# A change to a kernel

A Trainium2 kernel in Tile. Each change is traced through the code before it is run; then its result is given, and at the end why.

## The inputs

From the reference program:

~~~python
kernel_name = 'mk_adaln_d1_jaxref_r4_47b42b'
~~~

The reference program's inputs, by name, type and shape:

~~~text
L0_attn_input_: float32 [4, 512, 512]
L0_attn_in_proj_w: float32 [3136, 512]
L0_attn_conv1d_weight: float32 [2048, 1, 4]
L0_attn_conv1d_bias: float32 [2048]
L0_attn_z_bias: float32 [1024]
L0_attn_D: float32 [64]
L0_attn_out_proj_w: float32 [512, 1024]
L0_ffn_weight: float32 [512, 512]
L0_ffn_bias: float32 [512]
L0_c: float32 [4, 512]
L0_wmod: float32 [512, 3072]
~~~

## The kernel

This version passes the check below.

~~~python
from contextlib import ExitStack
from functools import partial
import numpy as np
import concourse.bass as bass
import concourse.tile as tile
from concourse import mybir
from concourse._compat import with_exitstack
from concourse.masks import make_identity
F32 = mybir.dt.float32
AF = mybir.ActivationFunctionType
ALU = mybir.AluOpType
AX = mybir.AxisListType
PSUM = bass.MemoryType.PSUM
P = 128
B, L, DM = 4, 512, 512
DI, NS, NG, NH = 1024, 64, 8, 64
HD = DI // NH
HPG = NH // NG
KS = 4
NCONV = DI + 2 * NG * NS
PROJ = NCONV + DI + NH
CH = 128
T = 256
NHALF = B * L // T
HPB = L // T
NK = DM // P
NKI = DI // P
EPS = 1e-5
SERIES = [1.0 / k for k in range(17, 1, -2)]
@with_exitstack
def adaln_mamba_block(
    ctx: ExitStack,
    tc: tile.TileContext,
    x: bass.AP,
    w_inT: bass.AP,
    conv_w: bass.AP,
    conv_b: bass.AP,
    z_b: bass.AP,
    d_skip: bass.AP,
    w_outT: bass.AP,
    ffn_w: bass.AP,
    ffn_b: bass.AP,
    cT: bass.AP,
    w_mod: bass.AP,
    out: bass.AP,
):
    nc = tc.nc
    mm = nc.tensor.matmul
    def bc(ap, n):
        return ap.unsqueeze(2).to_broadcast([ap.shape[0], ap.shape[1], n])
    def bc_mid(ap, n):
        return ap.unsqueeze(1).to_broadcast([ap.shape[0], n, ap.shape[1]])
    keep = ctx.enter_context(tc.tile_pool(name="keep", bufs=1))
    dram = ctx.enter_context(tc.tile_pool(name="dram", bufs=1, space=bass.MemoryType.DRAM))
    ps = ctx.enter_context(tc.tile_pool(name="ps", bufs=5, space=PSUM))
    wk = ctx.enter_context(tc.tile_pool(name="wk", bufs=2))
    xs_of = {}
    def load_x(h, queue=nc.sync):
        tiles = []
        for j in range(2):
            xt = wk.tile([P, DM], F32, tag="xa", name=f"x_{h}_{j}", bufs=3)
            queue.dma_start(xt, x[h * T + j * CH : h * T + (j + 1) * CH, :])
            tiles.append(xt)
        xs_of[h] = tiles
    ct = keep.tile([P, NK, B], F32, name="ct")
    nc.sync.dma_start(ct, cT)
    load_x(0, nc.scalar)
    ident = keep.tile([P, P], F32, name="ident")
    make_identity(nc, ident)
    ones = keep.tile([P, P], F32, name="ones")
    nc.gpsimd.memset(ones, 1.0)
    upto = keep.tile([P, P], F32, name="upto")
    nc.gpsimd.affine_select(
        out=upto, in_=ones, compare_op=ALU.is_ge, fill=0.0, base=0,
        pattern=[[1, P]], channel_multiplier=-1,
    )
    mhalf = keep.tile([P, 2], F32, name="mhalf")
    nc.gpsimd.memset(mhalf, -0.5)
    NXP = 4
    xpads = []
    for i in range(NXP):
        xp = keep.tile([P, 2, 2 * HPG * 2 * HD], F32, name=f"xpad{i}")
        nc.gpsimd.memset(xp, 0.0)
        xpads.append(xp)
    NE = 4
    decays = []
    for i in range(NE):
        et = keep.tile([P, HPG, CH], F32, name=f"decay{i}")
        nc.gpsimd.memset(et[CH // 2 :, :, 0 : CH // 2], 0.0)
        decays.append(et)
    win = keep.tile([P, NK, PROJ], F32, name="win")
    wout = keep.tile([P, NKI, DM], F32, name="wout")
    bwT = keep.tile([P, NK, DM], F32, name="bwT")
    modT = keep.tile([P, 4, NK, B], F32, name="modT")
    gate_d = dram.tile([B, 3, DM], F32, name="gate_d")
    sums_d = dram.tile([NHALF, 2, NH, CH], F32, name="sums_d")
    e_d = dram.tile([NHALF, 2, NH, CH], F32, name="e_d")
    r_d = dram.tile([NHALF, NH, 2, CH], F32, name="r_d")
    w_in_v = w_inT.rearrange("(k p) e -> p k e", p=P)
    def load_win(lo, hi, after=None):
        d = nc.sync.dma_start(win[:, :, lo:hi], w_in_v[:, :, lo:hi])
        if after is not None:
            tc.add_manual_dep(
                d.ins, after, mybir.DependencyInfo(mybir.DependencyClass.Sync, mybir.DependencyReason.DATA)
            )
    wm_v = w_mod.rearrange("(k p) e -> p k e", p=P)
    wms = {}
    def load_wm(t6, tiles):
        for k in range(NK):
            wms[t6, k] = tiles[k]
            last = nc.sync.dma_start(tiles[k], wm_v[:, k, t6 * DM : (t6 + 1) * DM])
        return last.ins.name
    def wm_tiles(t6, tag, bufs):
        return [wk.tile([P, DM], F32, tag=tag, name=f"wm{t6}_{k}", bufs=bufs) for k in range(NK)]
    wm1 = load_wm(1, wm_tiles(1, "z", 6))
    wm0 = load_wm(0, wm_tiles(0, "xs", 4))
    load_win(NCONV + DI, PROJ, wm1)
    load_win(DI, DI + NS * NG // 2, wm1)
    cw = keep.tile([P, NCONV // P, KS], F32, name="cw")
    nc.sync.dma_start(cw, conv_w)
    cb = keep.tile([P, NCONV // P], F32, name="cb")
    nc.sync.dma_start(cb, conv_b)
    zb = keep.tile([P, NKI], F32, name="zb")
    nc.sync.dma_start(zb, z_b)
    dsk = keep.tile([P, 1], F32, name="dsk")
    for c in range(2):
        nc.sync.dma_start(dsk[c * NH : (c + 1) * NH, :], d_skip.unsqueeze(1))
    load_win(DI + NS * NG, NCONV - NS * NG // 2, wm0)
    load_win(0, DI // 2)
    load_win(NCONV, NCONV + DI // 2)
    load_win(DI + NS * NG // 2, DI + NS * NG)
    load_win(NCONV - NS * NG // 2, NCONV)
    load_wm(2, [wout[:, k] for k in range(NK)])
    load_win(DI // 2, DI)
    load_wm(5, [wout[:, NK + k] for k in range(NK)])
    load_win(NCONV + DI // 2, NCONV + DI)
    sc = keep.tile([P, NK, 32], F32, name="sc")
    nc.vector.memset(sc, 0.0)
    ch = keep.tile([P, NK, B], F32, name="ch")
    th0 = keep.tile([P, NK, B], F32, name="th0")
    nc.vector.tensor_scalar(ch, ct, 0.5, None, ALU.mult)
    nc.scalar.activation(th0, ch, AF.Tanh)
    nc.vector.scalar_tensor_tensor(sc[:, :, 0:B], th0, 1.0, ch, ALU.add, ALU.mult)
    sel = keep.tile([P, B], F32, name="sel")
    nc.vector.tensor_add(sel, ident[:, 0:B], ident[:, 32 : 32 + B])
    for k in range(2, NK):
        nc.vector.tensor_add(sel, sel, ident[:, 32 * k : 32 * k + B])
    def scale_small():
        for v in (cw, cb, zb):
            nc.vector.tensor_scalar(v, v, 0.5, None, ALU.mult)
    def first_cols(t6, slot):
        pg = ps.tile([P, DM], F32, tag="mm", name=f"pg{t6}")
        for k in range(NK):
            mm(pg[32 * k : 32 * k + 32, :], sc[:, k, :], wms[t6, k], start=True, stop=True)
        row = wk.tile([P, DM], F32, tag="h2", name=f"row{t6}")
        nc.vector.tensor_copy(row, pg)
        pm = ps.tile([P, NK, B], F32, tag="mm", name=f"pm{t6}")
        for dt in range(NK):
            mm(pm[:, dt, :], row[:, dt * P : (dt + 1) * P], sel, start=True, stop=True)
        nc.vector.tensor_scalar(modT[:, slot], pm, 1.0 if t6 in (1, 4) else 0.0, None, ALU.add)
    def mod_row(t6):
        pg = ps.tile([B, DM], F32, tag="mm", name=f"pg{t6}")
        for k in range(NK):
            mm(pg, sc[:, k, 0:B], wms[t6, k], start=(k == 0), stop=(k == NK - 1))
        return pg
    def mod_cols(t6, slot):
        pg = mod_row(t6)
        row = wk.tile([B, DM], F32, tag="h2", name=f"row{t6}")
        nc.vector.tensor_scalar(row, pg, 1.0 if t6 in (1, 4) else 0.0, None, ALU.add)
        pm = ps.tile([P, NK, B], F32, tag="mm", name=f"pm{t6}")
        for dt in range(NK):
            nc.tensor.transpose(pm[:, dt, :], row[:, dt * P : (dt + 1) * P], ident[:B, :B])
        nc.vector.tensor_copy(modT[:, slot], pm)
    def gate_row(t6, res):
        pg = mod_row(t6)
        g = wk.tile([B, DM], F32, tag="t", name=f"g{t6}", bufs=1)
        sg = wk.tile([B, DM], F32, tag="h2", name=f"sg{t6}")
        ab = wk.tile([B, DM], F32, tag="h2", name=f"ab{t6}")
        nc.vector.tensor_copy(g, pg)
        nc.vector.tensor_scalar(sg, g, 0.0, 2.0, ALU.is_ge, ALU.mult)
        nc.vector.scalar_tensor_tensor(ab, g, -1.0, g, ALU.mult, ALU.max)
        nc.vector.tensor_scalar(ab, ab, 0.25, None, ALU.max)
        nc.vector.scalar_tensor_tensor(res, sg, -1.0, ab, ALU.add, ALU.mult)
    def gates_out():
        grow = wk.tile([B, 3, DM], F32, tag="gates", name="grow", bufs=1)
        brow = wk.tile([B, DM], F32, tag="th", name="brow")
        nc.sync.dma_start(brow, ffn_b.partition_broadcast(B))
        gate_row(2, grow[:, 0, :])
        gate_row(5, grow[:, 1, :])
        nc.vector.tensor_mul(grow[:, 2, :], grow[:, 1, :], brow)
        nc.sync.dma_start(gate_d, grow)
    def late_mod():
        load_wm(4, [bwT[:, k] for k in range(NK)])
        mod_cols(4, 3)
        load_wm(3, [bwT[:, k] for k in range(NK)])
        mod_cols(3, 2)
    def load_wout():
        nc.sync.dma_start(wout, w_outT.rearrange("(k p) e -> p k e", p=P))
    sws = {}
    def signs(o):
        fw = wk.tile([P, DM], F32, tag="h2", name=f"fw{o}")
        nc.sync.dma_start(fw, ffn_w[o * P : (o + 1) * P, :])
        alpha = wk.tile([P, 1], F32, tag="rs1", name=f"alpha{o}")
        nc.vector.tensor_reduce(alpha, fw, AX.X, ALU.add, apply_absolute_value=True)
        nc.vector.tensor_scalar(alpha, alpha, 1.0 / DM, None, ALU.mult)
        sw = wk.tile([P, DM], F32, tag="CB"[o % 2], name=f"sw{o}", bufs=3)
        nc.vector.tensor_scalar(sw, fw, 0.0, 2.0, ALU.is_ge, ALU.mult)
        nc.vector.tensor_scalar(sw, sw, -1.0, alpha, ALU.add, ALU.mult)
        nc.vector.tensor_sub(sw, sw, fw)
        nc.vector.tensor_add(sw, sw, fw)
        sws[o] = sw
    def turned_signs(h, o):
        sw = sws.pop(o)
        pt = ps.tile([P, NK, P], F32, tag="mm", name=f"pbw{o}")
        for i in range(NK):
            nc.tensor.transpose(pt[:, i, :], sw[:, i * P : (i + 1) * P], ident)
        nc.scalar.copy(bwT[:, :, o * P : (o + 1) * P], pt)
    def layer_norm(tiles, name, into=None):
        n = len(tiles)
        st = wk.tile([P, n, 6], F32, tag=f"st{n}", name=f"st_{name}")
        mv = wk.tile([P, n, 2], F32, tag=f"mv{n}", name=f"mv_{name}")
        rs = wk.tile([P, n], F32, tag=f"rs{n}", name=f"rs_{name}")
        for j, t in enumerate(tiles):
            nc.vector.bn_stats(st[:, j, :], t)
            nc.vector.bn_aggr(mv[:, j, :], st[:, j, :])
        nc.vector.tensor_scalar(rs, mv[:, :, 1], EPS, None, ALU.add)
        nc.gpsimd.tensor_tensor(rs, rs, mhalf[:, :n], ALU.pow)
        for j, t in enumerate(tiles):
            nc.vector.tensor_scalar(
                into[j], t, mv[:, j, 0:1], rs[:, j : j + 1], ALU.subtract, ALU.mult
            )
    H = [dict(B={}, C={}, xt={}, xs={}, bt={}, z={}) for _ in range(NHALF)]
    def f_norm(h):
        H[h]["xn"] = xs_of.pop(h)
        layer_norm(H[h]["xn"], f"a{h}", H[h]["xn"])
    def f_hT(h):
        b = h // HPB
        hT = wk.tile([P, NK, KS - 1 + T], F32, tag="hT", name=f"hT_{h}")
        if h % HPB == 0:
            nc.gpsimd.memset(hT[:, :, 0 : KS - 1], 0.0)
        else:
            nc.gpsimd.tensor_copy(hT[:, :, 0 : KS - 1], H[h - 1]["hT"][:, :, T:])
        for d2 in range(NK // 2):
            pt = ps.tile([P, 2, T], F32, tag="mm", name=f"phT_{h}_{d2}")
            for q in range(2):
                dt = 2 * d2 + q
                for j in range(2):
                    nc.tensor.transpose(
                        pt[:, q, j * CH : (j + 1) * CH], H[h]["xn"][j][:, dt * P : (dt + 1) * P], ident
                    )
            for q in range(2):
                dt = 2 * d2 + q
                nc.scalar.activation(
                    hT[:, dt, KS - 1 :], pt[:, q, :], AF.Identity,
                    bias=modT[:, 0, dt, b : b + 1], scale=modT[:, 1, dt, b : b + 1],
                )
        H[h]["hT"] = hT
    def f_dt(h):
        hT = H[h]["hT"]
        def small(tag, bufs=1):
            return wk.tile([P, CH], F32, tag=tag, name=f"{tag}_{h}", bufs=bufs)
        pa = ps.tile([P, CH], F32, tag="mm", name=f"pa_{h}")
        for k in range(NK):
            for c in range(2):
                mm(pa[c * NH : (c + 1) * NH, :], win[:, k, NCONV + DI :],
                   hT[:, k, KS - 1 + c * CH : KS - 1 + (c + 1) * CH], start=(k == 0), stop=(k == NK - 1))
        u, r, q, dt, relu = (small(n) for n in ("du", "dr", "dq", "da", "dl"))
        nc.vector.tensor_scalar(relu, pa, 0.0, None, ALU.max)
        nc.scalar.activation(u, pa, AF.Abs)
        nc.scalar.activation(u, u, AF.Exp, scale=-1.0)
        nc.vector.tensor_scalar(r, u, 2.0, None, ALU.add)
        nc.vector.reciprocal(r, r)
        nc.vector.tensor_mul(u, u, r)
        nc.vector.tensor_mul(q, u, u)
        nc.vector.tensor_scalar(dt, q, SERIES[0], None, ALU.mult)
        for cf in SERIES[1:]:
            nc.vector.scalar_tensor_tensor(dt, dt, cf, q, ALU.add, ALU.mult)
        nc.vector.scalar_tensor_tensor(dt, dt, 1.0, u, ALU.add, ALU.mult)
        nc.vector.scalar_tensor_tensor(dt, dt, 2.0, relu, ALU.mult, ALU.add)
        up = relu
        nc.vector.tensor_tensor_scan(up, ones, dt, 0.0, ALU.mult, ALU.add)
        sh = small("sh", 2)
        nc.vector.tensor_scalar(sh, up, up[:, CH // 2 - 1 : CH // 2], None, ALU.subtract)
        nc.sync.dma_start(sums_d[h].rearrange("c h s -> (c h) s"), sh)
        es = small("es", 2)
        nc.scalar.activation(es, up, AF.Exp, scale=-1.0)
        nc.sync.dma_start(e_d[h].rearrange("c h s -> (c h) s"), es)
        ntot = wk.tile([P, 1], F32, tag="ntot", name=f"ntot_{h}", bufs=1)
        nc.vector.tensor_scalar(ntot, up[:, CH - 1 : CH], -1.0, None, ALU.mult)
        ed = u
        nc.scalar.activation(ed, up, AF.Exp, bias=ntot)
        dg = q
        nc.vector.tensor_scalar(dg, ident, es[:, CH - 1 : CH], None, ALU.mult)
        nc.vector.reciprocal(r, dt)
        nc.vector.tensor_scalar(r, r, dsk, None, ALU.mult)
        for c in range(2):
            nc.sync.dma_start(r_d[h, :, c, :], r[c * NH : (c + 1) * NH, :])
        H[h].update(turn=(sh, ed, dg))
    def f_turned_sums(h):
        sh, ed, dg = H[h].pop("turn")
        pn = ps.tile([P, 2 * P + NH], F32, tag="mm", name=f"pn_{h}")
        nc.tensor.transpose(pn[:, 0:P], sh, ident)
        nc.tensor.transpose(pn[:, P : 2 * P], ed, ident)
        for r in range(2):
            mm(pn[r * NS : (r + 1) * NS, 2 * P :], ones[:, 0:NS],
               dg.rearrange("p (j r h) -> p j r h", r=2, h=HPG)[:, :, r, :], start=True, stop=True)
        st = wk.tile([P, 2 * P + NH], F32, tag="st", name=f"st_{h}")
        nc.scalar.copy(st, pn)
        H[h].update(
            st=st[:, 0:P], ed=st[:, P : 2 * P], dec=st[:, 2 * P :].rearrange("p (j h) -> p j h", h=HPG)
        )
    def proj(pm, h, col, lo):
        for k in range(NK):
            last = mm(pm, win[:, k, col : col + P], H[h]["hT"][:, k, lo:], start=(k == 0), stop=(k == NK - 1))
        return last.ins
    def conv_pair(h, t0, name, dst=None):
        u = wk.tile([P, 2, T], F32, tag="u", name=f"u_{name}_{h}", bufs=4)
        for j in range(2):
            t = t0 + j
            pm = ps.tile([P, KS - 1 + T], F32, tag="mm", name=f"pp_{name}{j}_{h}")
            H[h]["last"] = proj(pm, h, t * P, 0)
            nc.scalar.activation(
                u[:, j, :], pm[:, KS - 1 :], AF.Identity, bias=cb[:, t : t + 1], scale=cw[:, t, KS - 1 : KS]
            )
            for k in range(KS - 1):
                nc.vector.scalar_tensor_tensor(
                    u[:, j, :], pm[:, k : k + T], cw[:, t, k : k + 1], u[:, j, :], ALU.mult, ALU.add
                )
        th = wk.tile([P, 2, T], F32, tag="th", name=f"th_{name}_{h}")
        nc.scalar.activation(th, u, AF.Tanh)
        nc.vector.scalar_tensor_tensor(u if dst is None else dst, th, 1.0, u, ALU.add, ALU.mult)
        return u
    def to_tokens(src, name):
        pt = ps.tile([P, 2, 2, P], F32, tag="mm", name=f"pt_{name}")
        for c in range(2):
            for j in range(2):
                nc.tensor.transpose(pt[:, c, j, :], src[:, j, c * CH : (c + 1) * CH], ident)
        return pt
    def f_B(h, q):
        t = wk.tile([P, 2, T], F32, tag="B", name=f"B_{h}_{q}", bufs=3)
        conv_pair(h, DI // P + 2 * q, f"B{q}", t)
        H[h]["B"][q] = t
    def f_C(h, q):
        t = wk.tile([P, 2, T], F32, tag="C", name=f"C_{h}_{q}", bufs=3)
        conv_pair(h, (DI + NG * NS) // P + 2 * q, f"C{q}", t)
        H[h]["C"][q] = t
    def f_Bt(h, q):
        pt = to_tokens(H[h]["B"][q], f"bt_{h}_{q}")
        dst = wk.tile([P, 2, 2, P], F32, tag="bt", name=f"bt_{h}_{q}", bufs=3)
        nc.scalar.copy(dst, pt)
        H[h]["bt"][q] = dst
    def f_x(h, j):
        H[h]["xc", j] = conv_pair(h, 2 * j, f"x{j}")
    def f_xt(h, j):
        xc = H[h].pop(("xc", j))
        pt = to_tokens(xc, f"xt_{h}_{j}")
        xp = xpads[(4 * h + j) % NXP]
        nc.scalar.copy(
            xp.rearrange("p c (i q e) -> p (c i) q e", q=4, e=HD)[:, :, 0:4:3, :],
            pt.rearrange("p c j (i q e) -> p (c j i) q e", q=2, e=HD),
        )
        H[h]["xt"][j] = xp
        rr = wk.tile([P, 2, T], F32, tag="rr", name=f"rr_{h}_{j}")
        for r in range(2):
            lo = (2 * j + r) * HPG
            nc.sync.dma_start(
                rr[:, r, :],
                r_d[h, lo : lo + HPG].rearrange("h c s -> h (c s)").unsqueeze(1).to_broadcast([HPG, HD, T]),
            )
        xs = wk.tile([P, 2, T], F32, tag="xs", name=f"xs_{h}_{j}", bufs=4)
        nc.gpsimd.tensor_tensor(xs, xc, rr, ALU.mult)
        H[h]["xs"][j] = xs
    def f_z(h, j):
        pm = ps.tile([P, 2, T], F32, tag="mm", name=f"pp_z{j}_{h}")
        for q in range(2):
            H[h]["last"] = proj(pm[:, q, :], h, NCONV + (2 * j + q) * P, KS - 1)
        u = wk.tile([P, 2, T], F32, tag="u", name=f"uz_{h}_{j}", bufs=4)
        for q in range(2):
            nc.scalar.activation(
                u[:, q, :], pm[:, q, :], AF.Identity, bias=zb[:, 2 * j + q : 2 * j + q + 1], scale=0.5
            )
        th = wk.tile([P, 2, T], F32, tag="th", name=f"thz_{h}_{j}")
        nc.scalar.activation(th, u, AF.Tanh)
        z = wk.tile([P, 2, T], F32, tag="z", name=f"z_{h}_{j}", bufs=6)
        nc.vector.scalar_tensor_tensor(z, th, 1.0, u, ALU.add, ALU.mult)
        H[h]["z"][j] = z
    NP = NG // 2
    HPP = 2 * HPG
    states = {}
    U0, U1, G = {}, {}, {}
    n_decay = [0]
    def is_first(h, c):
        return h % HPB == 0 and c == 0
    def stage0(h, c, gp):
        n = f"{h}_{c}_{gp}"
        ets = []
        for r in range(2):
            et = decays[n_decay[0] % NE]
            n_decay[0] += 1
            lo = (2 * gp + r) * HPG
            src = sums_d[h, c, lo : lo + HPG, :]
            mid_z = CH // 2
            nc.sync.dma_start(
                et[0:mid_z].rearrange("p h s -> p (h s)"),
                src.rearrange("h s -> (h s)").partition_broadcast(mid_z),
            )
            nc.sync.dma_start(et[mid_z:, :, mid_z:], src[:, mid_z:].partition_broadcast(mid_z))
            ets.append(et)
        e = None
        if not is_first(h, c):
            e = wk.tile([P, 2, CH], F32, tag="e", name=f"e_{n}")
            for r in range(2):
                lo = (2 * gp + r) * HPG
                nc.sync.dma_start(
                    e[:, r, :],
                    e_d[h, c, lo : lo + HPG, :].unsqueeze(1).to_broadcast([HPG, HD, CH]),
                )
        U0[h, c, gp] = (ets, e)
    def glued(products):
        first = products[0]()
        with tc.issue_after(first.ins), tc.high_priority(offset=1000):
            for product in products[1:]:
                product()
    def by_rows(gy, slot, h, c, gp, stationary):
        return [
            partial(
                mm, gy[:, r, slot, :], stationary[part],
                H[h]["C"][gp // 2][part, gp % 2, c * CH : (c + 1) * CH], start=True, stop=True,
            )
            for r, part in enumerate((slice(0, NS), slice(NS, P)))
        ]
    def burst(old, new):
        gy = ps.tile([P, 2, 4, CH], F32, tag="gy", bufs=1, name="gy_" + "_".join(map(str, old or new)))
        products = []
        if old is not None:
            h, c, gp = old
            k = (h % HPB) * 2 + c
            if k > 0:
                products += by_rows(gy, 1, h, c, gp, states[h // HPB, k][:, gp, :])
                G[old, 1] = gy
        if new is not None:
            h, c, gp = new
            products += by_rows(gy, 0, h, c, gp, H[h]["B"][gp // 2][:, gp % 2, c * CH : (c + 1) * CH])
            G[new, 0] = gy
        glued(products)
    def stage1(h, c, gp):
        n = f"{h}_{c}_{gp}"
        ets, e = U0.pop((h, c, gp))
        gm = wk.tile([P, 2, CH], F32, tag="gm", name=f"gm_{n}", bufs=3)
        nc.vector.tensor_mul(gm, G.pop(((h, c, gp), 0))[:, :, 0, :], bc_mid(upto, 2))
        hd0 = c * NH + gp * HPP
        for r in range(2):
            for i in range(HPG):
                hd = hd0 + r * HPG + i
                nc.scalar.activation(
                    ets[r][:, i, :], ets[r][:, i, :], AF.Exp, bias=H[h]["st"][:, hd : hd + 1], scale=-1.0
                )
            nc.vector.scalar_tensor_tensor(
                ets[r], ets[r], 1.0, bc_mid(gm[:, r, :], HPG), ALU.min, ALU.mult
            )
        U1[h, c, gp] = (ets, e)
    def stage2(h, c, gp):
        n = f"{h}_{c}_{gp}"
        k = (h % HPB) * 2 + c
        b = h // HPB
        ets, e = U1.pop((h, c, gp))
        hd0 = c * NH + gp * HPP
        xp = H[h]["xt"][gp][:, c, :]
        xg = xp.rearrange("p (j q e) -> p j q e", q=4, e=HD)[:, :, 0:4:3, :]
        def by_head(v):
            return v.rearrange("p (j q) -> p j q", q=2).unsqueeze(3).to_broadcast([P, HPG, 2, HD])
        py = ps.tile([P, 2, CH], F32, tag="y", bufs=1, name=f"py_{n}")
        for r in range(2):
            glued([
                partial(
                    mm, py[32 * j : 32 * j + 32, r, :],
                    xp[:, r * 2 * P + 32 * (2 * j + q) : r * 2 * P + 32 * (2 * j + q) + 32],
                    ets[r][:, 2 * j + q, :], start=(q == 0), stop=(q == 1),
                )
                for q in range(2) for j in range(HPG // 2)
            ])
        cs = slice(c * CH, (c + 1) * CH)
        zg = H[h]["z"][gp][:, :, cs]
        xs = H[h]["xs"][gp][:, :, cs]
        t = wk.tile([P, 2, CH], F32, tag="gm", name=f"yt_{n}", bufs=3)
        ew = nc.vector if h == NHALF - 1 and c == 1 else nc.gpsimd
        if k > 0:
            nc.vector.tensor_mul(t, G.pop(((h, c, gp), 1))[:, :, 1, :], e)
            nc.vector.tensor_add(t, py, t)
            ew.tensor_add(t, t, xs)
        else:
            nc.vector.tensor_add(t, py, xs)
        ew.tensor_mul(zg, t, zg)
        if k < HPB * 2 - 1:
            if gp == 0:
                states[b, k + 1] = wk.tile([P, NP, P], F32, tag="S", name=f"S_{b}_{k + 1}")
            new = states[b, k + 1][:, gp, :]
            xd = wk.tile([P, HPG, 2, HD], F32, tag="xd", name=f"xd_{n}")
            nc.gpsimd.tensor_tensor(xd, xg, by_head(H[h]["ed"][:, hd0 : hd0 + HPP]), ALU.mult)
            xd2 = xd.rearrange("p j q e -> p (j q e)")
            pst = ps.tile([P, P], F32, tag="mm", name=f"pst_{n}")
            bt = H[h]["bt"][gp // 2][:, c, gp % 2, :]
            for r in range(2):
                mm(pst[r * NS : (r + 1) * NS, :], bt[:, r * NS : (r + 1) * NS], xd2[:, r * P : (r + 1) * P],
                   start=True, stop=True)
            if k == 0:
                nc.vector.tensor_copy(new, pst)
            else:
                nc.gpsimd.tensor_tensor(
                    new.rearrange("p (h e) -> p h e", e=HD),
                    states[b, k][:, gp, :].rearrange("p (h e) -> p h e", e=HD),
                    bc(H[h]["dec"][:, c * NP + gp, :], HD), ALU.mult,
                )
                nc.vector.tensor_add(new, new, pst)
    gates = {}
    def load_gates(b):
        gt = wk.tile([P, 3, DM], F32, tag="gates", name=f"gates_{b}", bufs=1)
        nc.sync.dma_start(gt, gate_d[b].partition_broadcast(P))
        gates[b] = gt
    tails = {}
    def load_res(h, c):
        xr = wk.tile([P, DM], F32, tag="xa", name=f"xr_{h}_{c}", bufs=3)
        nc.sync.dma_start(xr, x[h * T + c * CH : h * T + (c + 1) * CH, :])
        tails[h, c] = xr
    def tail1(h, c):
        b = h // HPB
        x2 = tails[h, c]
        po = ps.tile([P, DM], F32, tag="mm", name=f"po_{h}_{c}")
        for g in range(NKI):
            mm(po, H[h]["z"][g // 2][:, g % 2, c * CH : (c + 1) * CH], wout[:, g, :],
               start=(g == 0), stop=(g == NKI - 1))
        t = wk.tile([P, DM], F32, tag="t", name=f"t_{h}_{c}", bufs=1)
        nc.vector.tensor_mul(t, po, gates[b][:, 0, :])
        nc.vector.tensor_add(x2, x2, t)
        layer_norm([x2], f"f{h}_{c}", [t])
        nc.gpsimd.tensor_add(x2, x2, gates[b][:, 2, :])
        tails[h, c] = (x2, t)
    def tail2(h, c):
        b = h // HPB
        x2, xn = tails[h, c]
        pt = ps.tile([P, NK, CH], F32, tag="mm", name=f"ph2_{h}_{c}")
        h2 = wk.tile([P, NK, CH], F32, tag="h2", name=f"h2_{h}_{c}")
        for dt in range(NK):
            nc.tensor.transpose(pt[:, dt, :], xn[:, dt * P : (dt + 1) * P], ident)
        for dt in range(NK):
            nc.scalar.activation(
                h2[:, dt, :], pt[:, dt, :], AF.Identity,
                bias=modT[:, 2, dt, b : b + 1], scale=modT[:, 3, dt, b : b + 1],
            )
        tails[h, c] = (x2, h2)
    def tail3(h, c):
        b = h // HPB
        x2, h2 = tails.pop((h, c))
        pf = ps.tile([P, DM], F32, tag="mm", name=f"pf_{h}_{c}")
        for k in range(NK):
            mm(pf, h2[:, k, :], bwT[:, k, :], start=(k == 0), stop=(k == NK - 1))
        o = wk.tile([P, DM], F32, tag="h2", name=f"o_{h}_{c}")
        nc.vector.tensor_mul(o, pf, gates[b][:, 1, :])
        nc.vector.tensor_add(o, o, x2)
        nc.sync.dma_start(out[h * T + c * CH : h * T + (c + 1) * CH, :], o)
    def behind(h, f, *args):
        with tc.issue_after(H[h]["last"]):
            f(h, *args)
    FRONT = [
        (1, load_x, ()), (2, f_norm, ()), (3, f_hT, ()), (3, f_dt, ()),
        (4, f_B, (0,)), (4, f_C, (0,)), (5, f_x, (0,)), (5, f_x, (1,)), (5, behind, (f_turned_sums,)), (5, behind, (f_Bt, 0)),
        (6, f_B, (1,)), (6, behind, (f_xt, 0)), (6, f_C, (1,)), (6, behind, (f_xt, 1)),
        (7, f_x, (2,)), (7, behind, (f_Bt, 1)), (7, f_x, (3,)),
        (8, f_z, (0,)), (8, behind, (f_xt, 2)), (8, f_z, (1,)), (8, behind, (f_xt, 3)),
        (9, f_z, (2,)), (10, f_z, (3,)),
    ]
    def first_mod(h):
        first_cols(1, 1)
        first_cols(0, 0)
        scale_small()
    FIRST = [
        (-1, first_mod, ()), (-1, f_norm, ()), (-1, f_hT, ()), (-1, f_dt, ()), (-1, f_B, (0,)), (-1, f_C, (0,)), (-1, f_x, (0,)),
        (-1, f_turned_sums, ()), (-1, f_Bt, (0,)), (-1, f_x, (1,)), (-1, behind, (f_xt, 0)),
        (-1, f_z, (0,)), (-1, behind, (f_xt, 1)),
        (0, f_B, (1,)), (0, f_C, (1,)), (0, f_z, (1,)), (0, behind, (f_Bt, 1)),
        (1, f_x, (2,)), (1, f_x, (3,)), (1, f_z, (2,)), (1, behind, (f_xt, 2)),
        (2, f_z, (3,)), (2, behind, (f_xt, 3)),
    ]
    SECOND = [
        (0, load_x, ()), (1, f_norm, ()), (2, f_hT, ()), (2, f_dt, ()), (2, f_B, (0,)), (3, f_C, (0,)), (3, f_x, (0,)),
        (4, f_x, (1,)), (4, behind, (f_turned_sums,)), (4, behind, (f_Bt, 0)),
        (5, f_B, (1,)), (5, behind, (f_xt, 0)),
    ]
    SECOND += FRONT[FRONT.index((6, f_C, (1,))) :]
    NU = 2 * NP
    steps = {}
    def at(step, f, *args):
        steps.setdefault(step, []).append((f, args))
    for h in range(NHALF):
        for step, f, args in (FIRST, SECOND)[h] if h < 2 else FRONT:
            at(max(0, h - 1) * NU + step, f, h, *args)
        if h % HPB == 0:
            at(h * NU + 3, load_gates, h // HPB)
        if h == 0:
            at(0, gates_out)
            at(1, late_mod)
            at(1, load_wout)
            for o in range(NK):
                at(o // 2, signs, o)
                at(o // 2 + 1, behind, 0, turned_signs, o)
    for h in range(NHALF):
        for c in range(2):
            end = h * NU + (c + 1) * NP
            at(end - 1, load_res, h, c)
            at(end, tail1, h, c)
            at(end + 1, tail2, h, c)
            at(end + 2, tail3, h, c)
    units = [(h, c, gp) for h in range(NHALF) for c in range(2) for gp in range(NP)]
    for step in range(-1, max(steps) + 1):
        for f, args in steps.get(step, []):
            f(*args)
        new = units[step + 2 : step + 3] if step >= 0 else units[0:2]
        if step < 0:
            for unit in new:
                burst(None, unit)
                stage0(*unit)
                stage1(*unit)
        elif step < len(units):
            if new or not is_first(*units[step][:2]):
                burst(units[step], new[0] if new else None)
            stage2(*units[step])
            for unit in new:
                stage0(*unit)
                stage1(*unit)
_OUT = ((B, L, DM), np.float32)
def kernel(
    L0_attn_input_, L0_attn_in_proj_w, L0_attn_conv1d_weight, L0_attn_conv1d_bias, L0_attn_z_bias,
    L0_attn_D, L0_attn_out_proj_w, L0_ffn_weight, L0_ffn_bias, L0_c, L0_wmod,
):
    import concourse.bacc as bacc
    from concourse.bass_utils import run_bass_kernel_spmd
    def cols(v):
        v = np.asarray(v)
        v = v.reshape(v.shape[0] // P, P, *v.shape[1:])
        return np.ascontiguousarray(v.swapaxes(0, 1))
    ins = {
        "x": np.ascontiguousarray(np.asarray(L0_attn_input_).reshape(B * L, DM)),
        "w_inT": np.ascontiguousarray(np.asarray(L0_attn_in_proj_w).T),
        "conv_w": cols(np.asarray(L0_attn_conv1d_weight).reshape(NCONV, KS)),
        "conv_b": cols(L0_attn_conv1d_bias),
        "z_b": cols(L0_attn_z_bias),
        "d_skip": np.ascontiguousarray(L0_attn_D),
        "w_outT": np.ascontiguousarray(np.asarray(L0_attn_out_proj_w).T),
        "ffn_w": np.ascontiguousarray(L0_ffn_weight),
        "ffn_b": np.ascontiguousarray(L0_ffn_bias),
        "cT": cols(np.asarray(L0_c).T),
        "w_mod": np.ascontiguousarray(L0_wmod),
    }
    nc = bacc.Bacc("TRN2", target_bir_lowering=False, num_devices=1)
    aps = [
        nc.dram_tensor(f"in_{k}", v.shape, mybir.dt.from_np(v.dtype), kind="ExternalInput").ap()
        for k, v in ins.items()
    ]
    shape, dtype = _OUT
    res = nc.dram_tensor("res", (B * L, DM), mybir.dt.from_np(np.dtype(dtype)), kind="ExternalOutput").ap()
    with tile.TileContext(nc) as tc:
        adaln_mamba_block(tc, *aps, res)
    r = run_bass_kernel_spmd(nc, [{f"in_{k}": v for k, v in ins.items()}], core_ids=[0])
    return r.results[0]["res"].reshape(shape)
~~~

## The check

Each version is built for the chip and then run in the instruction-level simulator with its race detector on. The run must end, and the outputs must be finite and agree with the reference within bounds. A version can fail by a data race, a semaphore race, a deadlock, NaN or inf, wrong values, a read of memory that it has not written, or a refusal by the build. The simulator fills memory that was never written with NaN and refuses most reads of bytes that still belong to an earlier tile. Tile gives a tile its slot at its first write; tiles of one tag take their slots in the order in which the code first writes them, while other ready work may be reordered; a deadlock over slots is found when the kernel is built.

## Change 1, to the kernel above

~~~diff
--- before.py
+++ after.py
@@ -391,21 +391,39 @@
     n_decay = [0]
     def is_first(h, c):
         return h % HPB == 0 and c == 0
-    def stage0(h, c, gp):
-        n = f"{h}_{c}_{gp}"
-        ets = []
-        for r in range(2):
-            et = decays[n_decay[0] % NE]
-            n_decay[0] += 1
+    def load_sums(h, c, gp, ets):
+        for r, et in enumerate(ets):
             lo = (2 * gp + r) * HPG
             src = sums_d[h, c, lo : lo + HPG, :]
             mid_z = CH // 2
-            nc.sync.dma_start(
-                et[0:mid_z].rearrange("p h s -> p (h s)"),
-                src.rearrange("h s -> (h s)").partition_broadcast(mid_z),
-            )
+            nc.sync.dma_start(et[0:mid_z], src.partition_broadcast(mid_z))
             nc.sync.dma_start(et[mid_z:, :, mid_z:], src[:, mid_z:].partition_broadcast(mid_z))
-            ets.append(et)
+    def exps(h, c, gp, ets):
+        hd0 = c * NH + gp * HPP
+        for r in range(2):
+            for i in range(HPG):
+                hd = hd0 + r * HPG + i
+                nc.scalar.activation(
+                    ets[r][:, i, :], ets[r][:, i, :], AF.Exp, bias=H[h]["st"][:, hd : hd + 1], scale=-1.0
+                )
+    def own_decays():
+        n_decay[0] += 2
+        return [decays[(n_decay[0] - 2 + r) % NE] for r in range(2)]
+    wfree = [
+        win[:, k, lo : lo + HPG * CH].rearrange("p (h s) -> p h s", s=CH) for lo in (DI, 0) for k in range(NK)
+    ]
+    AHEAD = {}
+    def ahead(h, c, gp, n=None):
+        ets = own_decays() if n is None else wfree[2 * n : 2 * n + 2]
+        load_sums(h, c, gp, ets)
+        exps(h, c, gp, ets)
+        AHEAD[h, c, gp] = ets
+    def stage0(h, c, gp):
+        n = f"{h}_{c}_{gp}"
+        ets = AHEAD.get((h, c, gp))
+        if ets is None:
+            ets = own_decays()
+            load_sums(h, c, gp, ets)
         e = None
         if not is_first(h, c):
             e = wk.tile([P, 2, CH], F32, tag="e", name=f"e_{n}")
@@ -448,13 +466,9 @@
         ets, e = U0.pop((h, c, gp))
         gm = wk.tile([P, 2, CH], F32, tag="gm", name=f"gm_{n}", bufs=3)
         nc.vector.tensor_mul(gm, G.pop(((h, c, gp), 0))[:, :, 0, :], bc_mid(upto, 2))
-        hd0 = c * NH + gp * HPP
+        if (h, c, gp) not in AHEAD:
+            exps(h, c, gp, ets)
         for r in range(2):
-            for i in range(HPG):
-                hd = hd0 + r * HPG + i
-                nc.scalar.activation(
-                    ets[r][:, i, :], ets[r][:, i, :], AF.Exp, bias=H[h]["st"][:, hd : hd + 1], scale=-1.0
-                )
             nc.vector.scalar_tensor_tensor(
                 ets[r], ets[r], 1.0, bc_mid(gm[:, r, :], HPG), ALU.min, ALU.mult
             )
@@ -486,8 +500,12 @@
         ew = nc.vector if h == NHALF - 1 and c == 1 else nc.gpsimd
         if k > 0:
             nc.vector.tensor_mul(t, G.pop(((h, c, gp), 1))[:, :, 1, :], e)
-            nc.vector.tensor_add(t, py, t)
-            ew.tensor_add(t, t, xs)
+            if ew is nc.vector:
+                ew.tensor_add(t, t, xs)
+                ew.tensor_add(t, py, t)
+            else:
+                nc.vector.tensor_add(t, py, t)
+                ew.tensor_add(t, t, xs)
         else:
             nc.vector.tensor_add(t, py, xs)
         ew.tensor_mul(zg, t, zg)
@@ -551,13 +569,17 @@
     def tail3(h, c):
         b = h // HPB
         x2, h2 = tails.pop((h, c))
-        pf = ps.tile([P, DM], F32, tag="mm", name=f"pf_{h}_{c}")
-        for k in range(NK):
-            mm(pf, h2[:, k, :], bwT[:, k, :], start=(k == 0), stop=(k == NK - 1))
-        o = wk.tile([P, DM], F32, tag="h2", name=f"o_{h}_{c}")
-        nc.vector.tensor_mul(o, pf, gates[b][:, 1, :])
-        nc.vector.tensor_add(o, o, x2)
-        nc.sync.dma_start(out[h * T + c * CH : h * T + (c + 1) * CH, :], o)
+        parts = 2 if (h, c) == (NHALF - 1, 1) else 1
+        n = DM // parts
+        for i in range(parts):
+            pf = ps.tile([P, n], F32, tag="mm", name=f"pf{i}_{h}_{c}")
+            cols = slice(i * n, (i + 1) * n)
+            for k in range(NK):
+                mm(pf, h2[:, k, :], bwT[:, k, cols], start=(k == 0), stop=(k == NK - 1))
+            o = wk.tile([P, n], F32, tag="h2", name=f"o{i}_{h}_{c}")
+            nc.vector.tensor_mul(o, pf, gates[b][:, 1, cols])
+            nc.vector.tensor_add(o, o, x2[:, cols])
+            nc.sync.dma_start(out[h * T + c * CH : h * T + (c + 1) * CH, cols], o)
     def behind(h, f, *args):
         with tc.issue_after(H[h]["last"]):
             f(h, *args)
@@ -609,7 +631,10 @@
             at(end - 1, load_res, h, c)
             at(end, tail1, h, c)
             at(end + 1, tail2, h, c)
-            at(end + 2, tail3, h, c)
+            at(end + (4 if (h, c) == (NHALF - 1, 0) else 2), tail3, h, c)
+    h = NHALF - 1
+    for u, (step, *free) in enumerate(((-2,), (-1,), (-1, 0), (0, 1), (0, 2), (1, 3), (1,), (2,))):
+        at(h * NU + step, ahead, h, u // NP, u % NP, *free)
     units = [(h, c, gp) for h in range(NHALF) for c in range(2) for gp in range(NP)]
     for step in range(-1, max(steps) + 1):
         for f, args in steps.get(step, []):
~~~

### Trace

1. The diff in order:
   - `stage0` is split. `load_sums` does the two DMAs per tile, with a 3-D target in place of a flattened one. `exps` holds the Exp loop. `own_decays` takes two of the `decays`.
   - `wfree` makes eight [128, 8, 128] views of `win`: columns 1024:2048, then 0:1024, for k 0..3.
   - `ahead` loads and exponentiates a unit early and stores its tiles in `AHEAD`. `stage0` and `stage1` skip that work for such units.
   - `stage2` swaps two adds when `ew is nc.vector`.
   - `tail3` splits the last output into two column halves (tags `mm`, `h2`).
   - `tail3` of (7,0) moves to `end + 4`.
   - A schedule of eight `ahead` calls is added for h = 7.

2. Constants: T = 256, so NHALF = 8, HPB = 2, NP = 4 and NU = 8. HPG = 8 and NCONV = 2048. For h = 7, h*NU = 56. The calls are u0 at step 54 (own), u1 at 55 (own), u2 at 55 (free 0), u3 at 56 (free 1), u4 at 56 (free 2), u5 at 57 (free 3), u6 at 57 (own) and u7 at 58 (own). Unit u has index 56 + u in `units`.

3. `load_sums`: the target `et[0:mid_z]` is [64, 8, 128], and `src.partition_broadcast(mid_z)` has the same shape. The second DMA is unchanged. `sums_d[7]` is written by `f_dt`, FRONT offset 3, step 48 + 3 = 51. `H[7]["st"]` is set by `f_turned_sums` at step 53. Both precede step 54, so the sources are there.

4. `wfree`: is `win` still needed when it is overwritten? For h = 7 the columns 1024:2048 are read by `f_B`/`f_C` at steps 52 and 54, and free 0 and 1 write them at 55 and 56. The columns 0:1024 are read by `f_x` at steps 53 and 55, and free 2 and 3 write them at 56 and 57. `f_z` reads from 2048 up, and `f_dt` from 3072. No later projection needs the lost bytes, and tracked dependencies order the writes behind those matmuls.

5. The `wfree` tiles lack the zeroed block `et[CH // 2 :, :, 0 : CH // 2]`; they hold weights there. Exp gives exp(bias − w). Then `ets[r], 1.0, bc_mid(gm...), ALU.min, ALU.mult` caps it at 1 and multiplies by `gm`. `gm` has been multiplied by `upto`, which is 0 wherever free index < partition. The block becomes 0, as with the own tiles, whose block passes through exp(bias) too. These bytes were all loaded, so none are unwritten.

6. Own tiles: does any live unit still hold the pair that `ahead` takes? `own_decays` returns indices (n − 2 + r) % 4. Units take pairs in order. Steps of the main loop: step −1 does units 0 and 1, and step s does unit s + 2. Before unit u, `n_decay` is 2u. First trips: unit 0 takes decays 0,1; unit 1 takes 2,3; unit 2 takes 0,1 at step 0, after `stage2(*units[0])`. In the passing order, `stage2(*units[step])` comes before `stage0(*unit)` of unit step + 2, so two pairs suffice.

7. Near the end: unit 54 = (6,1,2) has n = 108, decays 0,1, filled by its `stage0`/`stage1` at step 52. Unit 55 has n = 110, decays 2,3, filled at step 53. At step 54 the loop first runs `for f, args in steps.get(step, []): f(*args)`. That includes `ahead(7, 0, 0)`: `n_decay` goes from 112 to 114 and the pair is 112 % 4 = 0, so decays 0,1. Its `load_sums` DMAs and `exps` overwrite those two tiles. Only afterwards does `stage2(*units[54])` run `ets, e = U1.pop((h, c, gp))` and give `ets[r][:, 2 * j + q, :]` to the matmuls. `U1` holds references, not copies.

8. Does a dependency restore the old order? The overwrite comes earlier in program order than the matmuls, so tracking makes the matmuls wait for the new contents. The accesses are ordered and there is no race. `decays` are `keep` tiles that never change slot, so no stale-tile refusal arises either. `issue_after` in `glued` only adds edges between matmuls. `NE = 4` is untouched by the diff.

9. What unit 54 then computes: `py` uses exp(sh_s − sh_t) of unit (7,0,0), neither capped at 1 nor multiplied by `gm`. For s > t the entries grow like the exponential of a sum of up to about 64 softplus values, far above 1. `stage1(7,0,0)` multiplies by its `gm` only after `stage2(54)`. The result reaches `zg` of h = 6, c = 1, gp = 2 and goes through `tail1` into output rows of batch 3. Magnitudes could become very large; whether `bn_stats` overflows depends on unseen input scales.

10. Step 55 repeats it: `ahead(7,0,1)` takes 114 % 4 = 2, decays 2,3, before `stage2(*units[55])`. For u6 at step 57 the pair is 0,1, whose holder, unit 56, ran `stage2` at step 56; for u7 at 58 the pair is 2,3, and unit 57 finished at step 57. Those two are sound.

11. The `stage2` swap: `ew.tensor_add(t, t, xs)` then `ew.tensor_add(t, py, t)` on vector, one PSUM input at most, same sum.

12. `tail3`: each half uses [128, 256] in one bank, and `bwT[:, k, cols]` is 256 columns. Tag `h2` has 2 slots: h2(7,1), o0, o1. o1 takes h2(7,1)'s slot, whose last readers, the pf1 matmuls, precede o1's first write, so there is no slot cycle. For (7,0), `tail3` at step 64 follows `tail2` at 61 and precedes `tail2(7,1)` at 65. `xa` with 3 slots holds x2 of (7,0) and of (7,1).

13. Weighing: the build should succeed and the run should end, since every new access is ordered. The certain fault on every schedule is decays 0,1 and 2,3 being replaced before `stage2` of units 54 and 55 reads them. The forecast is finite but wrong output for the second half of tokens in h = 6; an overflow to inf in the later normalisation is the smaller possibility.

Verdict before the run: it gives wrong values (chance of passing: 4 in 100).

### Result

The version produced NaN or inf.

~~~text
NonfiniteError: st_f6_1_7234 has 172 nonfinite elements, 22.395833333333336%
~~~

## Trying a fix

Steps 7 and 10 found it: `ahead(7, 0, 0)` and `ahead(7, 0, 1)` replace the decays of (6,1,2) and (6,1,3). The 172 nonfinite elements in `st_f6_1` are the overflow weighed in step 9. Both units need `stage0`'s later turn.

~~~diff
--- before.py
+++ after.py
@@ -634,5 +634,5 @@
             at(end + (4 if (h, c) == (NHALF - 1, 0) else 2), tail3, h, c)
     h = NHALF - 1
-    for u, (step, *free) in enumerate(((-2,), (-1,), (-1, 0), (0, 1), (0, 2), (1, 3), (1,), (2,))):
+    for u, (step, *free) in enumerate(((-1, 0), (0, 1), (0, 2), (1, 3), (1,), (2,)), 2):
         at(h * NU + step, ahead, h, u // NP, u % NP, *free)
     units = [(h, c, gp) for h in range(NHALF) for c in range(2) for gp in range(NP)]
~~~

Units 56 and 57 now take decays 0,1 and 2,3 after `stage2` of 54 and 55. Units 62 and 63 still get those pairs at steps 57 and 58, after `stage2` of 56 and 57. Six units stay early and no SBUF is added. The first run stopped before showing the `win` views and the split `tail3` to be right; their bounds and orders look sound, so that risk is small. Chance of passing: 91 in 100.

The patched version passed the check.

The passing run bears out the order fault, and the `wfree` views, swapped adds and split `tail3` passed with it, though none was tested alone; the patched version was not run on a chip. The patch cures the fault. It gives up the early loads and Exps of (7,0,0) and (7,0,1). "Both units need `stage0`'s later turn" holds only while they use the `decays` pairs: in tiles that no live unit holds, they could be loaded earlier.

## Why change 1 failed

The deciding rule comes from the code: two decay pairs suffice only if a pair is refilled after the `stage2` that reads it. In the passing kernel, `stage0` came after `stage2(*units[step])` within each step, and that order alone protected the tiles. Tracked dependencies keep the order in which the code is written, so they cannot restore it. The program's own order is wrong, so on a chip units 54 and 55 would read the wrong decays too.

The trace in hindsight. Steps 6 to 10 reach the true cause; the class is wrong at step 13, which ranked overflow as "the smaller possibility". The exponential was never given a number. Step 9's exp(sh_s − sh_t) also does not hold in the block that `load_sums` leaves zero, where there is no sh_t to subtract.

The printed code gives a scale: `dt` is softplus of `pa`, 0.693 when `pa` is 0. `sh` is centred at index 63, so the formerly zero block becomes exp(`sh` at s), up to 64 × 0.693 = 44.4 in the exponent. With 0.693 as ln 2 the exponential is 2^64, about 1.8e19, whose square, 2^128, is already at the fp32 limit of about 3.4e38, before 128 source tokens are summed. Inputs are not printed, so this is an estimate, but the variance that bn_stats prepares in `layer_norm` rests on squares of `x2`, and it pointed to NaN or inf.

No second fault was named, and none showed: the patched version passed with the `wfree` views, the add order and the split output as the change wrote them.

To carry over. When work is hoisted in a schedule that rotates a fixed set of buffers, check the refill against the last reader in code order. Where unmasked exponentials would be read, estimate their exponent, and the exponential and its square, before choosing between wrong values and overflow.
